# Reordering the router tail on the Scalar engine, the second score product on the Tensor engine, and the Tensor engine's warm-up before the experts

A Trainium2 kernel in raw Bass, reviewed for correctness before it was run.

## The reference

~~~python
import numpy as np
import jax
import jax.numpy as jnp
def _softmax(x, axis=-1):
    return jax.nn.softmax(x, axis=axis)
def _gelu(x):
    return jax.nn.gelu(x, approximate=True)
def _silu(x):
    return jax.nn.silu(x)
def _sigmoid(x):
    return jax.nn.sigmoid(x)
def _layernorm(x, axis=-1, eps=1e-05):
    m = jnp.mean(x, axis=axis, keepdims=True)
    v = jnp.var(x, axis=axis, keepdims=True)
    return (x - m) / jnp.sqrt(v + eps)
def _scatter_add(tgt, idx, src, axis=0):
    return tgt.at[idx].add(src)
def _segment_sum(src, seg, n):
    return jax.ops.segment_sum(src, seg, n)
kernel_name = 'mk_xattn_ffn_d1_seqx_r4_3f722a'
def setup_inputs(seed: int=0):
    np.random.seed(seed)
    _w = jnp.asarray
    def _rec_inputs():
        import jax
        import jax.numpy as jnp
        _rk = jax.random.key(seed)
        x = -0.0002928 + 1 * jax.random.normal(jax.random.fold_in(_rk, 1), (4, 512, 256), jnp.float32)
        _lenS = 512 - jax.random.randint(jax.random.fold_in(_rk, 7), (4,), 0, max(1, 512 // 4) + 1, jnp.int32)
        _lenS2 = 512 - jax.random.randint(jax.random.fold_in(_rk, 8), (4,), 0, max(1, 512 // 4) + 1, jnp.int32)
        _ctx_1024P = jax.random.normal(jax.random.fold_in(_rk, 11), (4, 16, 256), jnp.float32)
        _ctx_1024c = jax.random.dirichlet(jax.random.fold_in(_rk, 511), 0.3 * jnp.ones((16,), jnp.float32), (4, 512))
        _ctx_1024t = jnp.einsum('bsk,bkd->bsd', _ctx_1024c, _ctx_1024P)
        _ctx_1024t = _ctx_1024t * jax.lax.rsqrt(jnp.mean(jnp.square(_ctx_1024t)) + 1e-12) * 0.953939
        ctx_1024 = -1.39393e-06 + 0.999914 * (_ctx_1024t + 0.3 * jax.random.normal(jax.random.fold_in(_rk, 611), (4, 512, 256), jnp.float32))
        return (x, ctx_1024)
    x, ctx_1024 = _rec_inputs()
    def _L0_xattn_setup():
        import jax, jax.numpy as jnp
        import numpy as np
        EMB = 256
        NH = 8
        HD = EMB // NH
        EPS = 1e-06
        def _mlstm_head(q, k, v, ig, fg):
            S, DH = q.shape
            log_fg = jax.nn.log_sigmoid(fg)
            cs = jnp.concatenate([jnp.zeros((1, 1), q.dtype), jnp.cumsum(log_fg, axis=0)], axis=0)
            fg_mat_full = cs - cs.T
            ltr = jnp.tril(jnp.ones((S, S), bool))
            log_fg_matrix = jnp.where(ltr, fg_mat_full[1:, 1:], -jnp.inf)
            log_D = log_fg_matrix + ig.T
            max_log_D = jnp.max(log_D, axis=-1, keepdims=True)
            D = jnp.exp(log_D - max_log_D)
            qk = q @ (k.T / jnp.sqrt(jnp.asarray(DH, q.dtype)))
            C = qk * D
            normalizer = jnp.maximum(jnp.abs(C.sum(-1, keepdims=True)), jnp.exp(-max_log_D))
            return C / (normalizer + EPS) @ v
        key = jax.random.key(seed)
        ks = jax.random.split(key, 6)
        B, S = (2, 512)
        q = jax.random.normal(ks[0], (B, S, EMB), jnp.float32)
        k = jax.random.normal(ks[1], (B, S, EMB), jnp.float32)
        v = jax.random.normal(ks[2], (B, S, EMB), jnp.float32)
        igate_kernel = jax.random.normal(ks[3], (3 * EMB, NH), jnp.float32) * 0.02
        igate_bias = jax.random.normal(ks[4], (NH,), jnp.float32) * 0.1
        fgate_kernel = jax.random.normal(ks[5], (3 * EMB, NH), jnp.float32) * 0.02
        fgate_bias = jnp.linspace(3.0, 6.0, NH).astype(jnp.float32)
        return dict(q=q, k=k, v=v, igate_kernel=igate_kernel, igate_bias=igate_bias, fgate_kernel=fgate_kernel, fgate_bias=fgate_bias)
    _L0_xattn_all = _L0_xattn_setup()
    _L0_xattn_in = {k: v for k, v in _L0_xattn_all.items() if k in ('igate_kernel', 'igate_bias', 'fgate_kernel', 'fgate_bias')}
    del _L0_xattn_all
    def _L0_ffn_setup():
        import math
        import jax, jax.numpy as jnp
        import numpy as np
        CAPACITY_FACTOR = 1.25
        key = jax.random.key(seed)
        ks = jax.random.split(key, 5)
        B, S, H, F, E = (4, 1024, 256, 256, 32)
        scale_in = 1.0 / math.sqrt(H)
        scale_mid = 1.0 / math.sqrt(F)
        return {'x': jax.random.normal(ks[0], (B, S, H), dtype=jnp.float32), 'w_router': jax.random.normal(ks[1], (H, E), dtype=jnp.float32) * scale_in, 'w_gate': jax.random.normal(ks[2], (E, H, F), dtype=jnp.float32) * scale_in, 'w_up': jax.random.normal(ks[3], (E, H, F), dtype=jnp.float32) * scale_in, 'w_down': jax.random.normal(ks[4], (E, F, H), dtype=jnp.float32) * scale_mid}
    _L0_ffn_all = _L0_ffn_setup()
    _L0_ffn_in = {k: v for k, v in _L0_ffn_all.items() if k in ('w_router', 'w_gate', 'w_up', 'w_down')}
    del _L0_ffn_all
    return {'x': x, 'ctx_1024': ctx_1024, 'L0_xattn_igate_kernel': _L0_xattn_in['igate_kernel'], 'L0_xattn_igate_bias': _L0_xattn_in['igate_bias'], 'L0_xattn_fgate_kernel': _L0_xattn_in['fgate_kernel'], 'L0_xattn_fgate_bias': _L0_xattn_in['fgate_bias'], 'L0_ffn_w_router': _L0_ffn_in['w_router'], 'L0_ffn_w_gate': _L0_ffn_in['w_gate'], 'L0_ffn_w_up': _L0_ffn_in['w_up'], 'L0_ffn_w_down': _L0_ffn_in['w_down']}
def reference(x, ctx_1024, L0_xattn_igate_kernel, L0_xattn_igate_bias, L0_xattn_fgate_kernel, L0_xattn_fgate_bias, L0_ffn_w_router, L0_ffn_w_gate, L0_ffn_w_up, L0_ffn_w_down):
    import jax
    import jax.numpy as jnp
    def _L0_xattn_ref(q, k, v, igate_kernel, igate_bias, fgate_kernel, fgate_bias):
        import jax, jax.numpy as jnp
        import numpy as np
        EMB = 256
        NH = 8
        HD = EMB // NH
        EPS = 1e-06
        def _mlstm_head(q, k, v, ig, fg):
            S, DH = q.shape
            log_fg = jax.nn.log_sigmoid(fg)
            cs = jnp.concatenate([jnp.zeros((1, 1), q.dtype), jnp.cumsum(log_fg, axis=0)], axis=0)
            fg_mat_full = cs - cs.T
            ltr = jnp.tril(jnp.ones((S, S), bool))
            log_fg_matrix = jnp.where(ltr, fg_mat_full[1:, 1:], -jnp.inf)
            log_D = log_fg_matrix + ig.T
            max_log_D = jnp.max(log_D, axis=-1, keepdims=True)
            D = jnp.exp(log_D - max_log_D)
            qk = q @ (k.T / jnp.sqrt(jnp.asarray(DH, q.dtype)))
            C = qk * D
            normalizer = jnp.maximum(jnp.abs(C.sum(-1, keepdims=True)), jnp.exp(-max_log_D))
            return C / (normalizer + EPS) @ v
        B, S, H = q.shape
        x = jnp.concatenate([q, k, v], axis=-1)
        ig = x @ igate_kernel + igate_bias
        fg = x @ fgate_kernel + fgate_bias
        qh = q.reshape(B, S, NH, HD).swapaxes(1, 2)
        kh = k.reshape(B, S, NH, HD).swapaxes(1, 2)
        vh = v.reshape(B, S, NH, HD).swapaxes(1, 2)
        igp = ig.swapaxes(1, 2)[..., None]
        fgp = fg.swapaxes(1, 2)[..., None]
        h = jax.vmap(jax.vmap(_mlstm_head))(qh, kh, vh, igp, fgp)
        hf = h.astype(jnp.float32)
        h = (hf * jax.lax.rsqrt(jnp.mean(jnp.square(hf), axis=-1, keepdims=True) + 1e-06)).astype(h.dtype)
        return h.swapaxes(1, 2).reshape(B, S, H)
    def _L0_ffn_ref(x, w_router, w_gate, w_up, w_down):
        import math
        import jax, jax.numpy as jnp
        import numpy as np
        CAPACITY_FACTOR = 1.25
        B, S, H = x.shape
        E = w_gate.shape[0]
        T = B * S
        C = int(math.ceil(CAPACITY_FACTOR * T / E))
        xt = x.reshape(T, H)
        logits = xt @ w_router
        probs = jax.nn.softmax(logits, axis=-1)
        top1 = jnp.argmax(probs, axis=-1)
        gate = jnp.take_along_axis(probs, top1[:, None], axis=1)[:, 0]
        onehot = jax.nn.one_hot(top1, E, dtype=jnp.int32)
        pos = jnp.cumsum(onehot, axis=0)[jnp.arange(T), top1] - 1
        accepted = pos < C
        slot = jnp.where(accepted, top1 * C + pos, E * C)
        buf = jnp.zeros((E * C + 1, H), dtype=x.dtype).at[slot].set(xt)
        buf = buf[:E * C].reshape(E, C, H)
        g = jnp.einsum('ech,ehf->ecf', buf, w_gate)
        u = jnp.einsum('ech,ehf->ecf', buf, w_up)
        y = jnp.einsum('ecf,efh->ech', jax.nn.silu(g) * u, w_down)
        out_tok = y.reshape(E * C, H)[jnp.clip(slot, 0, E * C - 1)]
        out_tok = jnp.where(accepted[:, None], out_tok * gate[:, None], 0.0)
        return (xt + out_tok).reshape(B, S, H)
    x = x + _L0_xattn_ref(_layernorm(x, axis=-1), ctx_1024, ctx_1024, L0_xattn_igate_kernel, L0_xattn_igate_bias, L0_xattn_fgate_kernel, L0_xattn_fgate_bias)
    x = x + _L0_ffn_ref(_layernorm(x, axis=-1), L0_ffn_w_router, L0_ffn_w_gate, L0_ffn_w_up, L0_ffn_w_down)
    return x
_drawn_inputs = setup_inputs
def setup_inputs(seed=0):
    import zlib
    import numpy as np
    out = dict(_drawn_inputs(seed))
    spreads = {}
    factors = {'L0_xattn_igate_bias': 64.0}
    for name, (base, spread) in spreads.items():
        noise = np.random.default_rng([zlib.crc32(name.encode()), seed]).standard_normal(out[name].shape)
        drawn = base * np.exp(spread * noise) if base else spread * noise
        out[name] = jnp.asarray(drawn.astype(out[name].dtype))
    for name, factor in factors.items():
        out[name] = (out[name] * factor).astype(out[name].dtype)
    return out
~~~

## The kernel before

This version passed the check below.

Parts that the change does not touch are left out, as marked.

~~~python
from contextlib import ExitStack
import concourse.bass as bass
from concourse import mybir
ALU = mybir.AluOpType
ACT = mybir.ActivationFunctionType
F32 = mybir.dt.float32
BF16 = mybir.dt.bfloat16
I32 = mybir.dt.int32
U32 = mybir.dt.uint32
AX_X = mybir.AxisListType.X
P = 128
NEG = -1.0e30
LN_EPS = 1e-5
NORM_EPS = 1e-6
def build(nc, x, ctx_in, ik, ib, fk, fb, w_router, w_gate, w_up, w_down, consts, out):
    B, S, D = x.shape
    NH = ik.shape[1]
    HD = D // NH
    H1 = HD + 1
    CH = S // P
    NT = B * CH
    G = D // P
    HG = P // HD
    E = w_gate.shape[0]
    T = B * S
    C = -(-5 * T // (4 * E))
    SLOTS = E * C
    ROW = D + 4
    CW = 96
    NSLOT = 11
    LAG = 5
    CHOSEN = LAG + CH + 1
    xbuf = nc.dram_tensor("xbuf", [SLOTS, ROW], F32).ap()
# ... lines 34 to 37 left out
    with ExitStack() as stack:
        def sb(name, shape, dt=F32):
            return stack.enter_context(nc.sbuf_tensor(name, shape, dt))
        def psum(name, shape, dt=F32):
            return stack.enter_context(nc.psum_tensor(name, shape, dt))
        def sem(name):
            return stack.enter_context(nc.semaphore(name))
        W = sb("W", [P, NSLOT, 3, G, D])
# ... lines 46 to 82 left out
        NC = consts.shape[1]
# ... lines 84 to 96 left out
        R = B * NH
# ... lines 98 to 102 left out
        LATE = 5
        pool_f = qkT[:].rearrange("p a t -> p (a t)")
        NR = 16
# ... lines 106 to 124 left out
        def xtT_ps(n):
            return (pmisc if n <= NT - LAG else pq[:, n % 4])[:, 0:G * P]
        def log_ps(n):
            return (pmisc if n <= NT - LAG else pq[:, n % 4])[:, G * P:G * P + CW]
        cnt_ps = pmisc[:, 256 + CW:256 + CW + CH * E]
        x_in = [sem(f"x_in{b}") for b in range(B)]
# ... lines 131 to 160 left out
        cnt_read = sem("cnt_read")
        rows_out = sem("rows_out")
        erow_in = [sem(f"erow_in{i}") for i in range(4)]
        e_xt, e_xtT_done, e_xtT, e_base = sem("e_xt"), sem("e_xtT_done"), sem("e_xtT"), sem("e_base")
# ... lines 165 to 173 left out
        PAIRS = NT // 2 - 1
# ... lines 175 to 189 left out
        def _(sp):
# ... lines 191 to 244 left out
            def load_rows(q):
                sp.dma_start(erow[0:C, 4 * q % NR:4 * q % NR + 4, :],
                             xbuf[4 * q * C:4 * (q + 1) * C, :].rearrange("(e c) r -> c e r", c=C)
                             ).then_inc(erow_in[q % 4], 16)
            sp.wait_ge(rows_out, 16 * NT)
            for q in range(NR // 4):
                load_rows(q)
# ... lines 252 to 262 left out
        def _(pool):
# ... lines 264 to 286 left out
                        pool.wait_ge(signal, count)
                v = decay[:, n % 5, :].rearrange("p (h i) -> p h i", i=P)
                nc.gpsimd.partition_broadcast(v, m_seq[32 * b:32 * b + 1, :, c, :], channels=P).then_inc(mb_raw, 1)
                pool.wait_ge(mb_raw, n + 1)
                nc.gpsimd.affine_select(out=v, in_=v, compare_op=ALU.is_ge, fill=NEG, base=0,
                                        pattern=[[0, NH], [1, P]], channel_multiplier=-1).then_inc(mb_ready, 1)
            pool.wait_ge(ones_set, 2)
            pool.wait_ge(zeros_set, 2)
            broadcast_m(0, 0)
            broadcast_m(1, 0)
            broadcast_m(2, 0)
            def scatter_rows(b):
                pool.wait_ge(slot_ready, b + 1)
                if b == 0:
                    pool.wait_ge(init_out, 16)
                    pool.wait_ge(idset, 1)
                for n in range(b * CH, (b + 1) * CH):
                    nc.gpsimd.indirect_dma_start(
                        out=xbuf, out_offset=bass.IndirectOffsetOnAxis(ap=slot[:, n:n + 1], axis=0),
                        in_=rowsX[:, n, :], in_offset=None, bounds_check=SLOTS - 1,
                        oob_is_err=False).then_inc(rows_out, 16)
            def head_scale(u):
                pool.wait_ge(z_ready, u + 1)
                nc.gpsimd.tensor_tensor(small[:, 4 + u % 2, halves(u)].rearrange("p c h -> p (c h)"),
                                        small[:, 2 + u % 2, halves(u)].rearrange("p c h -> p (c h)"),
                                        neghalf[:, 0:NH * chunks_of(u)], ALU.pow).then_inc(r_ready, 1)
            def row_scale(u):
                pool.wait_ge(var_ready, u + 1)
                v = rowsX[:, rows_of(u), D + 1]
                nc.gpsimd.tensor_tensor(v, v, neghalf[:, 0:chunks_of(u)], ALU.pow).then_inc(rstd_ready, 1)
            for s in range(NT):
                if s + 3 < NT:
                    broadcast_m(s + 3, s)
                elif s >= NT - 2:
                    scatter_rows(s - NT + 2)
                if s % 2 == 0 and s >= 2:
                    head_scale((s - 2) // 2)
                if s % 2 == 1 and s >= 3:
                    row_scale((s - 3) // 2)
            for u in (PAIRS, PAIRS + 1):
                head_scale(u)
            for u in (PAIRS, PAIRS + 1):
                row_scale(u)
            scatter_rows(B - 2)
            scatter_rows(B - 1)
            for e in range(E + 2):
                if e < E:
                    pool.wait_ge(e_xt, e + 1)
                    if e >= 4:
                        pool.wait_ge(e_out, e - 3)
                    nc.gpsimd.tensor_tensor(ebase[0:C, e % 4, :], erow[0:C, e % NR, 0:D], ext[0:C, e % 2, :],
                                            ALU.add).then_inc(e_base, 1)
                d = e - 2
                if d == 0:
                    for i in range(2):
                        pool.wait_ge(base_out[i], 16 * NT // 2)
                if d >= 0:
                    pool.wait_ge(e_out, d + 1)
                    nc.gpsimd.indirect_dma_start(
                        out=out_rows, out_offset=bass.IndirectOffsetOnAxis(
                            ap=erow[0:C, d % NR, D + 3:D + 4].bitcast(U32), axis=0),
                        in_=eout[0:C, d % 4, :], in_offset=None, bounds_check=T - 1,
                        oob_is_err=False).then_inc(e_stored[d % 4], 16)
        @block.scalar
        def _(act):
            for n in range(NT):
                act.wait_ge(tr1_ready, n + 1)
                nc.scalar.copy(qkT[:, :, chunk(n)],
                               pq[:, n % 4, :].rearrange("p (a t) -> p a t", t=P)).then_inc(qk_copied, 1)
            act.wait_ge(gatesT_done, 1)
            act.wait_ge(par_in2, 16 * (1 + 2 * B))
            nc.scalar.activation(logf[0:R, :], pearly[R:2 * R, :], ACT.Abs, bias=bias[R:2 * R, 0:1]).then_inc(act_gate, 1)
            act.wait_ge(act_gate, 1)
            nc.scalar.activation(logf[0:R, :], logf[0:R, :], ACT.Exp, scale=-1.0).then_inc(act_gate, 1)
            act.wait_ge(act_gate, 2)
            nc.scalar.activation(logf[0:R, :], logf[0:R, :], ACT.Ln, bias=1.0).then_inc(softplus_ready, 1)
            act.wait_ge(args_ready, 1)
            nc.scalar.activation(args[0:3 * R, :], args[0:3 * R, :], ACT.Exp).then_inc(exps_ready, 1)
            act.wait_ge(tokT_done, 1)
            nc.scalar.copy(tok[:], pstate[:].rearrange("p (c r) -> p c r", c=CH)).then_inc(tok_ready, 1)
            act.wait_ge(tok_ready, 1)
            def values(n):
                if n % CH == 0:
                    act.wait_ge(c_in[n // CH], 16)
                if n >= 4:
                    act.wait_ge(own_done, n - 3)
                    act.wait_ge(vp_ready, n_state(n - 4))
                nc.scalar.copy(ve[:, n % 4, 0:NH * H1].rearrange("p (h d) -> p h d", h=NH)[:, :, 0:HD],
                               ctxN[:, n, :].rearrange("p (h d) -> p h d", h=NH)).then_inc(ve_ready, 1)
            act.wait_ge(ones_set, 1)
            def decay_of(n):
                b, c = divmod(n, CH)
                act.wait_ge(mb_ready, n + 1)
                for h in range(NH):
                    v = decay[:, n % 5, h * P:(h + 1) * P]
                    last = nc.scalar.activation(v, v, ACT.Exp,
                                                bias=tok[:, c, 3 * R + b * NH + h:3 * R + b * NH + h + 1])
                last.then_inc(exp_done, 1)
            def squares(u):
                act.wait_ge(hs_ready, first(u) + chunks_of(u))
                if 1 <= u <= PAIRS:
                    act.wait_ge(z_ready, u)
                nc.scalar.activation(sq[:, halves(u)], hs[:, sums_of(u), :, 0:HD], ACT.Square,
                                     scale=float(HD) ** -0.5).then_inc(sq_ready, 1)
            def norm_x1(n):
                act.wait_ge(coef_ready, unit_of(n) + 1)
                if n >= 2:
                    act.wait_ge(xtT_done, n - 1)
                nc.scalar.activation(xt[:, n % 2, :], rowsX[:, n, 0:D], ACT.Identity, bias=bcoef[:, n, 1:2],
                                     scale=rowsX[:, n, D + 1:D + 2]).then_inc(xt_ready, 1)
            def copy_x1(n):
                act.wait_ge(xtT_done, n + 1)
                if n >= 2:
                    act.wait_ge(log_done, n - 1)
                nc.scalar.copy(xtT[:, n % 2], xtT_ps(n).rearrange("p (g t) -> p g t", g=G)).then_inc(xtT_ready, 1)
            def base_rows(n):
                act.wait_ge(coef_ready, unit_of(n) + 1)
                if n >= 2:
                    act.wait_ge(base_out[n % 2], 16 * (n // 2))
                nc.scalar.activation(base[:, n % 2, :], rowsX[:, n, 0:D], ACT.Identity,
                                     bias=bcoef[:, n, 1:2], scale=bcoef[:, n, 0:1]).then_inc(base_ready, 1)
            def copy_logits(n):
                act.wait_ge(log_done, n + 1)
                if n >= CH and n % CH == 0:
                    act.wait_ge(hot_ready, n // CH)
                nc.scalar.copy(logits[:, n % CH, :], log_ps(n)[:, 0:E]).then_inc(log_ready, 1)
            def exp_logits(b):
                act.wait_ge(lexp_in, b + 1)
                nc.scalar.activation(lwork[:, 1], lwork[:, 0], ACT.Exp).then_inc(lexp_ready, 1)
            values(0)
            values(1)
            decay_of(0)
            for s in range(NT):
                if s + 1 < NT:
                    decay_of(s + 1)
                if s + 2 < NT:
                    values(s + 2)
                if s >= LAG:
                    norm_x1(s - LAG)
                if s >= LAG + 1:
                    copy_logits(s - LAG - 1)
                if s >= CHOSEN and (s - CHOSEN) % CH == 0:
                    exp_logits((s - CHOSEN) // CH)
                if s >= LAG:
                    copy_x1(s - LAG)
                if s % 2 == 0 and s >= 2:
                    squares((s - 2) // 2)
                if s == NT - 1:
                    squares(PAIRS)
                if s >= LAG:
                    base_rows(s - LAG)
            n = NT - LAG
            norm_x1(n)
            copy_logits(n - 1)
            copy_x1(n)
            squares(PAIRS + 1)
            copy_logits(n)
            norm_x1(n + 1)
            norm_x1(n + 2)
            copy_x1(n + 1)
            copy_x1(n + 2)
            norm_x1(n + 3)
            norm_x1(n + 4)
            copy_x1(n + 3)
            exp_logits(B - 2)
            copy_logits(n + 1)
            copy_logits(n + 2)
            copy_logits(n + 3)
            copy_x1(n + 4)
            copy_logits(n + 4)
            base_rows(n)
            base_rows(n + 1)
            exp_logits(B - 1)
            for i in range(2, LAG):
                base_rows(n + i)
            for e in range(E):
                act.wait_ge(e_gu, e + 1)
                if e >= 2:
                    act.wait_ge(e_h, e - 1)
                nc.scalar.activation(esil[:, e % 2],
                                     pq[:, e % 2, 0:G * CW].rearrange("p (g c) -> p g c", g=G)[:, :, 0:C],
                                     ACT.Silu).then_inc(e_sil, 1)
        @block.tensor
        def _(pe):
            def gates(n):
                pe.wait_ge(qk_copied, n + 1)
                for i in range(2 * G):
                    last = nc.tensor.matmul(pown[:, n * 2 * NH:n * 2 * NH + CW], qkT[:, i, chunk(n)], wg[:, i, :],
                                            start=(i == 0), stop=(i == 2 * G - 1))
                last.then_inc(gates_done, 1)
            pe.wait_ge(cst_in, 16)
            for n in range(NT):
                if n % CH == 0:
                    pe.wait_ge(c_in[n // CH], 16)
                pe.wait_ge(xn_ready, n + 1)
                if n >= 4:
                    pe.wait_ge(qk_copied, n - 3)
                for i in range(2 * G):
                    src = xn[:, n % 4, i * P:(i + 1) * P] if i < G else ctxN[:, n, (i - G) * P:(i - G + 1) * P]
                    last = nc.tensor.transpose(pq[:, n % 4, i * P:(i + 1) * P], src, ident)
                last.then_inc(tr1_ready, 1)
                if n == 1:
                    pe.wait_ge(wg_ready, 3)
                if n >= 1:
                    gates(n - 1)
            gates(NT - 1)
            pe.wait_ge(gates_copied, 1)
            for c in range(CH):
                last = nc.tensor.transpose(pearly[0:2 * R, chunk(c)], gsb[:, c * 2 * R:(c + 1) * 2 * R], ident)
            last.then_inc(gatesT_done, 1)
            def scores(n):
                pe.wait_ge(qm_in[n % 2], 16 * HG * (n // 2 + 1))
                if n >= 2:
                    pe.wait_ge(c_ready, n - 1)
                for g in range(G):
                    last = nc.tensor.matmul(pq[:, 2 * (n % 2) + g, :], kT[:, g, chunk(n)],
                                            qm[:, n % 2, g].rearrange("p h i -> p (h i)"), start=True, stop=True)
                last.then_inc(scores_done, 1)
            scores(0)
            scores(1)
            pe.wait_ge(exps_ready, 1)
            pe.wait_ge(args_ready, 2)
            for c in range(CH):
                last = nc.tensor.transpose(pstate[:, chunk(c)], args[:, chunk(c)], ident)
            last.then_inc(tokT_done, 1)
            pe.wait_ge(chsel_ready, 1)
            nc.tensor.matmul(pmisc[:, 0:2 * B * G], headrow[R:2 * R, :], gsb[R:2 * R, 0:2 * B * G],
                             start=True, stop=True).then_inc(chdec_done, 1)
            def outputs(n):
                c = n % CH
                if c > 0:
                    pe.wait_ge(state_ready, n_state(n - 1))
                    if n_state(n - 1) > 1:
                        pe.wait_ge(carried_ready, n_state(n - 1) - 1)
                    for g in range(G):
                        w = HG * H1
                        last = nc.tensor.matmul(early[:, g * w:(g + 1) * w], qT[:, g, chunk(n)],
                                                state[:, n_state(n - 1) % 2, g, :], start=True, stop=True)
                    last.then_inc(early_done, 1)
                pe.wait_ge(c_ready, n + 1)
                pe.wait_ge(ve_ready, n + 1)
                if n == 0:
                    pe.wait_ge(gates_copied, 1)
                else:
                    pe.wait_ge(hs_ready, n)
                for h in range(NH):
                    last = nc.tensor.matmul(pown[:, h * H1:h * H1 + CW], decay[:, n % 5, h * P:(h + 1) * P],
                                            ve[:, n % 4, h * H1:h * H1 + CW], start=True, stop=True)
                last.then_inc(own_done, 1)
            def state_sum(n):
                k = n_state(n)
                pe.wait_ge(vp_ready, k)
                if k > 1:
                    pe.wait_ge(fresh_ready, k - 1)
                else:
                    pe.wait_ge(tok_ready, 1)
                w = HG * H1
                for g in range(G):
                    last = nc.tensor.matmul(pstate[:, g * w:(g + 1) * w], ctxN[:, n, g * P:(g + 1) * P],
                                            vp[:, k % 2, g * HG:(g + 1) * HG, :].rearrange("p h d -> p (h d)"),
                                            start=True, stop=True)
                last.then_inc(state_done, 1)
            def router(n):
                pe.wait_ge(xtT_ready, n + 1)
                if n == 0:
                    pe.wait_ge(par_in2, 16 * (1 + 2 * B))
                for g in range(G):
                    last = nc.tensor.matmul(log_ps(n), xtT[:, n % 2, g, :], wr[:, g, :], start=(g == 0),
                                            stop=(g == G - 1))
                last.then_inc(log_done, 1)
            def counts(b):
                pe.wait_ge(hot_ready, b + 1)
                for t in range(CH):
                    o_ = cnt_ps[:, t * E:(t + 1) * E]
                    nc.tensor.matmul(o_, ones, hotsum[:], start=True, stop=False)
                    for u in range(t):
                        nc.tensor.matmul(o_, ones, hot[:, b, u, :], start=False, stop=False)
                    last = nc.tensor.matmul(o_, tri, hot[:, b, t, :], start=False, stop=True)
                last.then_inc(cnt_done, 1)
            def transpose_x1(n):
                pe.wait_ge(xt_ready, n + 1)
                if n == 0:
                    pe.wait_ge(chdec_ready, 1)
                for g in range(G):
                    last = nc.tensor.transpose(xtT_ps(n)[:, g * P:(g + 1) * P], xt[:, n % 2, g * P:(g + 1) * P], ident)
                last.then_inc(xtT_done, 1)
            for s in range(NT):
                if s >= 2:
                    scores(s)
                if s % CH < CH - 1:
                    state_sum(s)
                if s >= LAG + 1:
                    if s > CHOSEN:
                        pe.wait_ge(cnt_read, (s - CHOSEN - 1) // CH + 1)
                    router(s - LAG - 1)
                if s >= 1:
                    outputs(s - 1)
                if s >= LAG:
                    if s > LAG:
                        pe.wait_ge(log_ready, s - LAG)
                    transpose_x1(s - LAG)
                if s >= CHOSEN and (s - CHOSEN) % CH == 0:
                    pe.wait_ge(xtT_ready, s - LAG + 1)
                    counts((s - CHOSEN) // CH)
            n = NT - LAG
            pe.wait_ge(cnt_read, B - 2)
            router(n - 1)
            outputs(NT - 1)
            pe.wait_ge(log_ready, n)
            transpose_x1(n)
            router(n)
            pe.wait_ge(c_ready, NT)
            transpose_x1(n + 1)
            transpose_x1(n + 2)
            router(n + 1)
            router(n + 2)
            transpose_x1(n + 3)
            router(n + 3)
            pe.wait_ge(log_ready, n + 1)
            counts(B - 2)
            transpose_x1(n + 4)
            router(n + 4)
            pe.wait_ge(cnt_read, B - 1)
            counts(B - 1)
            def e_transpose(e):
                pe.wait_ge(e_xt, e + 1)
                if e >= 2:
                    pe.wait_ge(e_xtT, e - 1)
                bank = (pown, pearly)[e % 2]
                v = ext[0:C, e % 2, :].rearrange("c (p g) -> c g p", g=G)
                for g in range(G):
                    last = nc.tensor.transpose(bank[:, g * C:(g + 1) * C], v[:, g, :], ident[0:C, 0:C])
                last.then_inc(e_xtT_done, 1)
            def e_gate_up(e):
                s = e % NSLOT
                pe.wait_ge(w_in[s], 48 * (e // NSLOT + 1))
                pe.wait_ge(e_pad, 1)
                pe.wait_ge(e_xtT, e + 1)
                if e >= 2:
                    pe.wait_ge(e_h, e - 1)
                for m in range(2):
                    for j in range(G):
                        o_ = pq[:, e % 2, (m * G + j) * CW:(m * G + j + 1) * CW]
                        for g in range(G):
                            w = W[:, s, m, g, :].rearrange("p (m j) -> p j m", j=G)[:, j, :]
                            last = nc.tensor.matmul(o_, w, extT[:, e % 2, g, :], start=(g == 0), stop=(g == G - 1))
                last.then_inc(e_gu, 1)
            def e_down(e):
                pe.wait_ge(e_h, e + 1)
                if e >= 2:
                    pe.wait_ge(e_out, e - 1)
                for j in range(G):
                    last = nc.tensor.matmul(pq[0:C, 2 + e % 2, 0:D], ehT[:, e % 2, j, :], W[:, e % NSLOT, 2, j, :],
                                            start=(j == 0), stop=(j == G - 1))
                last.then_inc(e_y, 1)
            pe.wait_ge(rows_out, 16 * NT)
            pe.wait_ge(fresh_ready, n_state(NT - 1))
            for _ in range(8):
                nc.tensor.matmul(pstate[:, 0:P], ident, ident, start=True, stop=True)
            e_transpose(0)
            for e in range(E):
                if e + 1 < E:
                    e_transpose(e + 1)
                e_gate_up(e)
                if e >= 1:
                    e_down(e - 1)
            e_down(E - 1)
        @block.vector
        def _(dve):
            V = nc.vector
            V.memset(wg[:], 0.0).then_inc(wg_ready, 1)
            V.memset(hotsum[:], 0.0).then_inc(cstb_set, 1)
            def xn_of(b):
                dve.wait_ge(rstd1_ready, b + 1)
                for n in range(b * CH, (b + 1) * CH):
                    if n >= 4:
                        dve.wait_ge(tr1_ready, n - 3)
                    V.tensor_scalar(xn[:, n % 4, :], rowsX[:, n, 0:D], mv1[:, n, 0:1], mv1[:, n, 1:2],
                                    ALU.subtract, ALU.mult).then_inc(xn_ready, 1)
            for b in range(B):
                dve.wait_ge(x_in[b], 16)
                for n in range(b * CH, (b + 1) * CH):
                    V.bn_stats(st1[:, n, :], rowsX[:, n, 0:D]).then_inc(gate_step, 1)
                for n in range(b * CH, (b + 1) * CH):
                    dve.wait_ge(gate_step, CH * 2 * b + b + n - b * CH + 1)
                    V.bn_aggr(mv1[:, n, :], st1[:, n, :]).then_inc(gate_step, 1)
                dve.wait_ge(gate_step, b * (2 * CH + 1) + 2 * CH)
                v = mv1[:, b * CH:(b + 1) * CH, 1]
                V.tensor_scalar(v, v, LN_EPS, None, ALU.add).then_inc(ln1_ready, 1)
                V.engine_nop().then_inc(gate_step, 1)
                if b > 1:
                    xn_of(b - 1)
                elif b == 0:
                    xn_of(0)
                    dve.wait_ge(wg_ready, 1)
                    dve.wait_ge(par_in, 16 * 2)
                    wgs = wg[:, :, 0:2 * NH].rearrange("p a (i h) -> p a i h", i=2)
                    V.tensor_copy(wgs[:, 0:G], wg_in[:, 0:G]).then_inc(wg_ready, 1)
                    V.tensor_tensor(wgs[:, G:2 * G], wg_in[:, G:2 * G], wg_in[:, 2 * G:3 * G],
                                    ALU.add).then_inc(wg_ready, 1)
                    dve.wait_ge(cst_in, 16)
                    V.tensor_copy(cstb[:], tri_f).then_inc(cstb_set, 1)
            xn_of(B - 1)
            gs = [B * (2 * CH + 1)]
            def step(ins):
                gs[0] += 1
                ins.then_inc(gate_step, 1)
                dve.wait_ge(gate_step, gs[0])
            dve.wait_ge(gates_done, NT)
            for c in range(CH):
                last = V.tensor_copy(gsb[:, c * 2 * R:(c + 1) * 2 * R].rearrange("p (g b h) -> p g b h", g=2, b=B),
                                     pgate[:, c])
            last.then_inc(gates_copied, 1)
            dve.wait_ge(act_gate, 1)
            dve.wait_ge(gatesT_done, 1)
            dve.wait_ge(par_in2, 16 * (1 + 2 * B))
            V.tensor_scalar(gates_sb[0:2 * R, :], pearly[0:2 * R, :], bias[:, 0:1], None,
                            ALU.add).then_inc(gatesT_copied, 1)
            dve.wait_ge(gatesT_copied, 1)
            step(V.tensor_scalar(cumf[0:R, :], gates_sb[R:2 * R, :], 0.0, None, ALU.min))
            dve.wait_ge(softplus_ready, 1)
            step(V.tensor_tensor(logf[0:R, :], cumf[0:R, :], logf[0:R, :], ALU.subtract))
            dve.wait_ge(ones_set, 2)
            step(V.tensor_tensor_scan(cumf[0:R, :], one_row[0:R, :], logf[0:R, :], 0.0, ALU.mult, ALU.add))
            step(V.tensor_tensor(a_row[0:R, :], gates_sb[0:R, :], cumf[0:R, :], ALU.subtract))
            step(V.tensor_tensor_scan(m_row[0:R, :], a_row[0:R, :], a_row[0:R, :], -3.0e38, ALU.max, ALU.max))
            V.tensor_scalar(one_row[0:R, :], m_row[0:R, :], -1.0, None, ALU.mult).then_inc(m_ready, 1)
            mr = m_row[0:R, :].rearrange("p (c i) -> p c i", c=CH)
            ar = a_row[0:R, :].rearrange("p (c i) -> p c i", c=CH)
            ends = mr[:, :, P - 1:P].broadcast_to([R, CH, P])
            A = args[:].rearrange("p (c i) -> p c i", c=CH)
            V.tensor_tensor(A[0:R], ar, ends, ALU.subtract)
            V.memset(A[R:2 * R, 0, :], 0.0)
            V.tensor_tensor(A[R:2 * R, 1:CH, :], mr[:, 0:CH - 1, P - 1:P].broadcast_to([R, CH - 1, P]), mr[:, 1:CH, :],
                            ALU.subtract)
            V.scalar_tensor_tensor(out=args[2 * R:3 * R, :], in0=cumf[0:R, :], scalar=-1.0, in1=m_row[0:R, :],
                                   op0=ALU.mult, op1=ALU.subtract).then_inc(args_ready, 1)
            V.tensor_copy(args[3 * R:4 * R, :], a_row[0:R, :]).then_inc(args_ready, 1)
            dve.wait_ge(exps_ready, 1)
            sel = gsb[R:2 * R, 0:2 * B * G].rearrange("p (g k) -> p g k", k=2)
            V.tensor_tensor(sel, bgmask[R:2 * R, :].unsqueeze(2).broadcast_to([R, B * G, 2]),
                            A[R:2 * R, 1:3, P - 1:P].rearrange("p a b -> p b a").broadcast_to([R, B * G, 2]),
                            ALU.mult).then_inc(chsel_ready, 1)
            dve.wait_ge(chdec_done, 1)
            V.tensor_copy(chdec[:], pmisc[:, 0:2 * B * G].rearrange("p (g k) -> p g k", k=2)).then_inc(chdec_ready, 1)
            dve.wait_ge(tok_ready, 1)
            dve.wait_ge(chdec_ready, 1)
            def decay_scores(n):
                dve.wait_ge(scores_done, n + 1)
                dve.wait_ge(exp_done, n + 1)
                V.scalar_tensor_tensor(out=decay[:, n % 5, :],
                                       in0=pq[:, 2 * (n % 2):2 * (n % 2) + 2, :].rearrange("p g i -> p (g i)"),
                                       scalar=float(HD) ** -0.5, in1=decay[:, n % 5, :],
                                       op0=ALU.mult, op1=ALU.mult).then_inc(c_ready, 1)
            def combine(n):
                b, c = divmod(n, CH)
                if n >= 4:
                    dve.wait_ge(norm_step, n // 2 - 1)
                ow = own.rearrange("p (h d) -> p h d", h=NH)
                if c > 0:
                    w = tok[:, c, R + b * NH:R + (b + 1) * NH].unsqueeze(2).broadcast_to([P, NH, H1])
                    dve.wait_ge(early_done, n_state(n - 1))
                    V.tensor_tensor(carried[:], early.rearrange("p (h d) -> p h d", h=NH), w,
                                    ALU.mult).then_inc(carried_ready, 1)
                    dve.wait_ge(carried_ready, n_state(n - 1))
                    dve.wait_ge(own_done, n + 1)
                    V.tensor_tensor(hs[:, n % 4], ow, carried[:], ALU.add).then_inc(hs_ready, 1)
                else:
                    dve.wait_ge(own_done, n + 1)
                    V.tensor_copy(hs[:, n % 4], ow).then_inc(hs_ready, 1)
            def normalizer(u):
                b, c = divmod(first(u), CH)
                dve.wait_ge(hs_ready, first(u) + chunks_of(u))
                total = hs[:, sums_of(u), :, HD]
                n0, mean_sq = small[:, 0, halves(u)], small[:, 1, halves(u)]
                link(V.scalar_tensor_tensor(out=n0, in0=total, scalar=-1.0, in1=total, op0=ALU.mult, op1=ALU.max))
                link(V.tensor_tensor(n0, n0, tok[:, c:c + chunks_of(u), 2 * R + b * NH:2 * R + (b + 1) * NH], ALU.max))
                link(V.tensor_scalar(n0, n0, NORM_EPS, None, ALU.add))
                link(V.tensor_tensor(n0, n0, n0, ALU.mult))
                dve.wait_ge(sq_ready, u + 1)
                link(V.tensor_reduce(mean_sq, sq[:, halves(u)], AX_X, ALU.add))
                if u >= 2:
                    dve.wait_ge(r_ready, u - 1)
                V.scalar_tensor_tensor(out=small[:, 2 + u % 2, halves(u)], in0=n0, scalar=1e-6, in1=mean_sq,
                                       op0=ALU.mult, op1=ALU.add).then_inc(z_ready, 1)
            links = [0]
            def link(ins):
                links[0] += 1
                ins.then_inc(route_step, 1)
                dve.wait_ge(route_step, links[0])
            def scaled_values(n):
                b, c = divmod(n, CH)
                dve.wait_ge(ve_ready, n + 1)
                if n_state(n) > 2:
                    dve.wait_ge(state_done, n_state(n) - 2)
                w = tok[:, c, b * NH:(b + 1) * NH].unsqueeze(2).broadcast_to([P, NH, H1])
                V.tensor_tensor(vp[:, n_state(n) % 2],
                                        ve[:, n % 4, 0:NH * H1].rearrange("p (h d) -> p h d", h=NH), w,
                                        ALU.mult).then_inc(vp_ready, 1)
            def update_state(n):
                k = n_state(n)
                b, c = divmod(n, CH)
                dve.wait_ge(state_done, k)
                if k > 1:
                    dve.wait_ge(state_ready, k - 1)
                if c == 0:
                    if k > 1:
                        dve.wait_ge(early_done, k - 1)
                    V.tensor_tensor(state[:, k % 2].rearrange("p g w -> p (g w)"), pstate[:, 0:G * HG * H1],
                                    blockmask, ALU.mult).then_inc(fresh_ready, 1)
                    dve.wait_ge(fresh_ready, k)
                    V.engine_nop().then_inc(state_ready, 1)
                    return
                V.tensor_tensor(fresh[:], pstate[:, 0:G * HG * H1], blockmask, ALU.mult).then_inc(fresh_ready, 1)
                dve.wait_ge(fresh_ready, k)
                dve.wait_ge(early_done, max(1, k - 2))
                w = HG * H1
                for g in range(G):
                    last = V.scalar_tensor_tensor(out=state[:, k % 2, g, :], in0=state[:, (k - 1) % 2, g, :],
                                                  scalar=chdec[:, b * G + g, c - 1:c], in1=fresh[:, g * w:(g + 1) * w],
                                                  op0=ALU.mult, op1=ALU.add)
                last.then_inc(state_ready, 1)
            def residual(u):
# ... lines 810 to 946 left out
_INS = ['x', 'ctx_1024', 'L0_xattn_igate_kernel', 'L0_xattn_igate_bias', 'L0_xattn_fgate_kernel',
        'L0_xattn_fgate_bias', 'L0_ffn_w_router', 'L0_ffn_w_gate', 'L0_ffn_w_up', 'L0_ffn_w_down']
def shape_constants(B, D, NH, E):
    import numpy as np
    HD = D // NH
    G, HG, H1 = D // P, P // HD, HD + 1
    R = B * NH
# ... lines 954 to 956 left out
    blockmask = np.tile((p[:, None] // HD == head[None, :]) * HD ** -0.5, (1, G))
# ... lines 958 to 960 left out
    rev = np.tile(E - np.arange(E), (P, 1))
# ... lines 962 to 964 left out
def kernel(**inputs):
# ... lines 966 to 971 left out
    for name in _INS:
        a = _np.ascontiguousarray(inputs[name])
        arrays[f"in_{name}_dram"] = a
        args.append(nc.dram_tensor(f"in_{name}_dram", a.shape, _mybir.dt.from_np(a.dtype), kind="ExternalInput").ap())
# ... lines 976 to 978 left out
    args.append(nc.dram_tensor("in_consts_dram", c.shape, _mybir.dt.from_np(c.dtype), kind="ExternalInput").ap())
    args.append(nc.dram_tensor("out_0_dram", (b, s, d), _mybir.dt.float32, kind="ExternalOutput").ap())
# ... lines 981 to 984 left out
~~~

## The change

The change shortens three stretches where the Tensor engine waits. The last router input `copy_x1(n + 4)` is copied ahead of the remaining logits, so the last router product can start sooner. `scores(1)` moves into the main loop, so the transposes that produce `tok` are not queued behind it. The warm-up products before the experts start one row scatter earlier and grow from 8 to 12, so that the array is still warm when the first expert's rows arrive.

~~~diff
--- before.py
+++ after.py
@@ -448,13 +448,11 @@
             norm_x1(n + 3)
             norm_x1(n + 4)
             copy_x1(n + 3)
             exp_logits(B - 2)
-            copy_logits(n + 1)
-            copy_logits(n + 2)
-            copy_logits(n + 3)
             copy_x1(n + 4)
-            copy_logits(n + 4)
+            for i in range(1, LAG):
+                copy_logits(n + i)
             base_rows(n)
             base_rows(n + 1)
             exp_logits(B - 1)
             for i in range(2, LAG):
@@ -502,9 +500,8 @@
                     last = nc.tensor.matmul(pq[:, 2 * (n % 2) + g, :], kT[:, g, chunk(n)],
                                             qm[:, n % 2, g].rearrange("p h i -> p (h i)"), start=True, stop=True)
                 last.then_inc(scores_done, 1)
             scores(0)
-            scores(1)
             pe.wait_ge(exps_ready, 1)
             pe.wait_ge(args_ready, 2)
             for c in range(CH):
                 last = nc.tensor.transpose(pstate[:, chunk(c)], args[:, chunk(c)], ident)
@@ -570,9 +567,9 @@
                 for g in range(G):
                     last = nc.tensor.transpose(xtT_ps(n)[:, g * P:(g + 1) * P], xt[:, n % 2, g * P:(g + 1) * P], ident)
                 last.then_inc(xtT_done, 1)
             for s in range(NT):
-                if s >= 2:
+                if s >= 1:
                     scores(s)
                 if s % CH < CH - 1:
                     state_sum(s)
                 if s >= LAG + 1:
@@ -638,11 +635,11 @@
                 for j in range(G):
                     last = nc.tensor.matmul(pq[0:C, 2 + e % 2, 0:D], ehT[:, e % 2, j, :], W[:, e % NSLOT, 2, j, :],
                                             start=(j == 0), stop=(j == G - 1))
                 last.then_inc(e_y, 1)
-            pe.wait_ge(rows_out, 16 * NT)
+            pe.wait_ge(rows_out, 16 * (NT - 1))
             pe.wait_ge(fresh_ready, n_state(NT - 1))
-            for _ in range(8):
+            for _ in range(12):
                 nc.tensor.matmul(pstate[:, 0:P], ident, ident, start=True, stop=True)
             e_transpose(0)
             for e in range(E):
                 if e + 1 < E:
~~~

## The check

The check is the build for the chip, then a run in the instruction-level simulator with its race detector on. The run must end, and the outputs must be finite and agree with the reference within bounds. The ways it can end:

A. it passes
B. a data race: two accesses to the same memory (SBUF, PSUM or DRAM) that nothing orders, a PSUM bank conflict among them
C. a semaphore race: a wait that different increments can meet, or an increment or clear that is not ordered with a wait and can change what the wait sees
D. deadlock or hang: instructions wait on each other for ever, whether the build finds the cycle, the simulator stops, or the run times out
E. NaN or inf turns up in an output or on the way
F. wrong values: finite, but they differ from the reference by more than the check allows
G. a read of memory that was never written or still holds another tile's data, or an access out of bounds
H. the build refuses the kernel: no space, an operand or instruction that the hardware rules do not allow, or a check of the builder such as low-precision accumulation
I. the chip stops the program with an error

## The review, before the run

Sizes: NT = 16, CH = 4, LAG = 5, B = 4, E = 32, and `n = NT - LAG` = 11 in the tails.

**Scalar tail.** `copy_x1(15)` now precedes `copy_logits(12..14)`.
- It waits for `xtT_done` 16 and `log_done` 14. The Tensor engine issues `router(13)`, `transpose_x1(14)`, `router(14)`, `counts(2)`, `transpose_x1(15)`.
- `counts(2)` needs `hot_ready` 3 and `log_ready` 12. The latter comes from `copy_logits(11)`, which is earlier on the Scalar engine.
- The old `copy_logits(12)` itself waited for `hot_ready` 3 (`act.wait_ge(hot_ready, n // CH)`), so the third `hot_ready` cannot depend on `log_ready` 13. `exp_logits(B - 2)` still comes first. There is no cycle.
- `xtT[:, 1]` is overwritten only after `router(13)`, by `log_done` 14.
- Tokens 12 to 15 use `pq` banks 0 to 3, one each. Delaying the logits copies therefore puts no reader and writer on one bank. `router(15)` writes bank 3, and `copy_logits(15)` waits for `log_done` 16.

**`scores(1)` in the loop.** The order is now `scores(0)`, `state_sum(0)`, `scores(1)`, `state_sum(1)`, `outputs(0)`.
- `scores_done` still rises once per chunk, in order. `scores(1)` writes `pq` banks 2 and 3, whose earlier readers finished before `gates(15)`.
- A deadlock would need the Vector engine to issue `decay_scores(1)` before `scaled_values(0)`, or SP to wait for `scores_done` 2 before a transfer that `state_sum(0)` needs.
- From chunk 1 on, the old loop already placed `scores(s + 1)` after `state_sum(s)`, so a regular Vector loop has the safe order. The prologues are not shown, so a small risk remains.

**Warm-up buffers.** The twelve products write only `pstate[:, 0:P]` after `fresh_ready` reaches its last value, and they read the constant `ident`. No expert code shown reads `pstate`. The extra four are harmless.

**Data ordering after the weaker wait.** `e_transpose(0)` still waits for `e_xt`. Its rows come from `erow`, which SP loads only after `sp.wait_ge(rows_out, 16 * NT)`. The scattered rows and the reuse of `pown`, `pearly` and `pq` do not need the Tensor engine's own `rows_out` wait. Values should be right.

**The `rows_out` wait itself** deserves the least trust: `pe.wait_ge(rows_out, 16 * (NT - 1))`.
- Sixteen indirect transfers each add 16, for a total of 256. `scatter_rows` issues four per batch with no wait on an earlier completion. The last group waits only for `slot_ready`.
- All sixteen may be outstanding. The old threshold of 256 required every one. The new threshold of 240 is met by any fifteen, or by partial counts spread over all sixteen.
- The Trainium skill, page "DMA: Bandwidth & Descriptors", says that transfers on one queue have no guaranteed write-completion order. It also says that two in flight on one semaphore can satisfy a wait meant for one of them.
- So the wait does not name transfer 14 or any fixed set, and the sixteenth increment is unordered with it. That is a semaphore race even though no data hangs on it.
- The other visible DMA waits avoid this form. `x_in`, `c_in`, `qm_in[n % 2]`, `base_out[n % 2]`, `erow_in[q % 4]` and `w_in[s]` are split, so that a wait always asks for everything outstanding on its semaphore. `par_in2` is awaited at one total, `16 * (1 + 2 * B)`.
- The change would be accepted only if the detector treats transfers on the Pool queue as finishing in order. The four `e_stored` semaphores on that same queue suggest that it does not.

**Shapes, dtypes, numerics, space:** unchanged. No new operand form and no new allocation.

Chances: A 23%, B 3%, C 66%, D 5%, E 0.5%, F 1%, G 0.5%, H 0.5%, I 0.5%.

Forecast: C

## The result

The version failed with a semaphore race.

~~~text
SemaphoreRace: PE (I-2056) waits for semaphore $186 rows_out >= 240, which can be met by Pool (I-531) (incremented it to 16), Pool (I-534) (incremented it to 32), Pool (I-537) (incremented it to 48), Pool (I-540) (incremented it to 64), Pool (I-546) (incremented it to 80), Pool (I-549) (incremented it to 96), Pool (I-552) (incremented it to 112), Pool (I-555) (incremented it to 128), Pool (I-569) (incremented it to 144), Pool (I-572) (incremented it to 160), Pool (I-575) (incremented it to 176), Pool (I-578) (incremented it to 192), Pool (I-582) (incremented it to 208), Pool (I-585) (incremented it to 224), Pool (I-588) (incremented it to 240) and also by Pool (I-534) (incremented it to 32), Pool (I-537) (incremented it to 48), Pool (I-540) (incremented it to 64), Pool (I-546) (incremented it to 80), Pool (I-549) (incremented it to 96), Pool (I-552) (incremented it to 112), Pool (I-555) (incremented it to 128), Pool (I-569) (incremented it to 144), Pool (I-572) (incremented it to 160), Pool (I-575) (incremented it to 176), Pool (I-578) (incremented it to 192), Pool (I-582) (incremented it to 208), Pool (I-585) (incremented it to 224), Pool (I-588) (incremented it to 240), Pool (I-591) (incremented it to 256): on hardware the wait may pass after either.
~~~

## The repair

A later version passed the same check. Against the failing version:

~~~diff
--- before.py
+++ after.py
@@ -630,21 +630,21 @@
                 last.then_inc(e_gu, 1)
             def e_down(e):
                 pe.wait_ge(e_h, e + 1)
                 if e >= 2:
                     pe.wait_ge(e_out, e - 1)
                 for j in range(G):
                     last = nc.tensor.matmul(pq[0:C, 2 + e % 2, 0:D], ehT[:, e % 2, j, :], W[:, e % NSLOT, 2, j, :],
                                             start=(j == 0), stop=(j == G - 1))
                 last.then_inc(e_y, 1)
-            pe.wait_ge(rows_out, 16 * (NT - 1))
+            pe.wait_ge(slot_ready, B)
             pe.wait_ge(fresh_ready, n_state(NT - 1))
-            for _ in range(12):
+            for _ in range(32):
                 nc.tensor.matmul(pstate[:, 0:P], ident, ident, start=True, stop=True)
             e_transpose(0)
             for e in range(E):
                 if e + 1 < E:
                     e_transpose(e + 1)
                 e_gate_up(e)
                 if e >= 1:
                     e_down(e - 1)
             e_down(E - 1)
~~~

## Why

**The lines.** `scatter_rows(b)` issues four indirect transfers per batch, each ending in `.then_inc(rows_out, 16)`. With B = 4 and NT = 16 that gives sixteen transfers and a final count of 256. The waits inside `scatter_rows` are on `slot_ready` and, for batch 0, on `init_out` and `idset`. None is on `rows_out`, so nothing shown makes one transfer finish before a later one is issued.

The change replaced `pe.wait_ge(rows_out, 16 * NT)` by `pe.wait_ge(rows_out, 16 * (NT - 1))`. The threshold fell from 256 to 240.

**The arithmetic.** At 256 all sixteen increments are needed, so only one set can meet the wait. At 240 fifteen are enough, and any one may be missing.

The message lists two such sets. The first runs from I-531 to I-588, which the run counted to 240. The second runs from I-534 to I-591. In the lines printed, `rows_out` is incremented only in `scatter_rows`, sixteen times. Counted in that order, I-531 is `n = 0` and I-591 is `n = 15`. The first set therefore lacks the last transfer and the second lacks the first.

A late first transfer is allowed, because nothing shown waits for it separately. When the Tensor engine passes the wait, it is undetermined which transfers have landed. That is what the checker rejects.

**The repair.** `pe.wait_ge(slot_ready, B)` takes the Tensor engine off `rows_out`. The remaining wait shown on that semaphore is `sp.wait_ge(rows_out, 16 * NT)`, which needs every increment.

The new wait uses the value that the Pool engine awaits for its last batch, `pool.wait_ge(slot_ready, b + 1)` with b = 3. The line that increments `slot_ready` is left out, but the repaired version passed the check.

This removes the ambiguous wait and does not merely hide it. The Tensor engine needs only a signal of roughly when to begin warming up, and the data does not depend on that signal:
- The warm-up products read `ident` and write `pstate`, behind `pe.wait_ge(fresh_ready, n_state(NT - 1))`.
- `e_transpose(0)` has its own `pe.wait_ge(e_xt, e + 1)`.
- The loads of `erow` shown are issued after SP has seen 256; the code that makes `ext` is left out.

**Lines that have nothing to do with it.** `range(32)` in place of `range(12)` only alters the number of warm-up products. `slot_ready` reaches B before the last batch's scatters are issued, so the warm-up can now start earlier and may have longer to fill.

The new order of `copy_x1(n + 4)` and `copy_logits`, and the move of `scores(1)` into the loop, both stay in the repaired version. It passed, so neither fails this check.

Restoring `16 * NT` alone would also remove the ambiguity and would give up the earlier start (not run with the rest of this change).

**Not settled.** The message stops at the first failure. It does not show whether any output would have differed. Nothing printed shows whether the longer warm-up made the kernel faster.

## On a chip

On the chip the wait could pass with a different set of transfers landed from run to run: the Trainium skill, page "DMA: Bandwidth & Descriptors", says that transfers in flight are not ordered in completion and that sharing one semaphore lets a later one fill the count. By the code shown this would only shift the start of the warm-up products, because the expert rows are ordered by SP's wait for 256 and by `e_xt`, whose producer is left out; so wrong values are not to be expected (not run).

## The review in hindsight

The forecast was right. The deciding step was to count what may be outstanding: "The old threshold of 256 required every one. The new threshold of 240 is met by any fifteen". The review reached it by noticing that `scatter_rows` never waits for an earlier completion. It also kept two questions apart, whether the data is safe and whether the wait is well defined, so the harmless consequence did not lead it to a pass.

One supporting sentence claimed too much. For the other DMA semaphores it says that "a wait always asks for everything outstanding on its semaphore". The issuing code for `qm_in`, `base_out` and `w_in` is among the lines left out, so that could not be checked from the page. The split into several semaphores only suggests it. The repaired version's pass is consistent with the claim.

The 23% for a pass rested on the detector perhaps treating the Pool queue as finishing in order. The message, which lets the first transfer be the one missing, answers that.

## What to carry to other kernels

When a change lowers a wait on a DMA semaphore below the total that may be outstanding, count the transfers issued without an intervening completion wait. If a different subset of them can reach the threshold, the wait is a semaphore race, even when no data depends on it. Issue order on one queue does not make an "all but the last" wait well defined. To start early, a signal that comes before the transfers can serve, but first check that no data after the wait depends on them. Where data does depend on them, check that the wait needs every increment.
